# A change to a kernel

A Trainium2 kernel in raw Bass. Each change is traced through the code before it is run; then its result is given, and at the end why.

## The inputs

From the reference program:

~~~python
kernel_name = 'mk_xattn_seq_d4_seqx_r4_6a656a'
~~~

The reference program's inputs, by name, type and shape:

~~~text
x: float32 [16, 256, 256]
ctx_1024: float32 [16, 120, 256]
itok_BxS_0_255: int32 [16, 256]
mask_BxS2_bf1: bool [16, 120]
L0_xattn_Wq: float32 [256, 256]
L0_xattn_Wk: float32 [256, 256]
L0_xattn_Wv: float32 [256, 256]
L0_xattn_Wo: float32 [256, 256]
L0_xattn_g_q: float32 [256]
L0_xattn_g_c: float32 [256]
L0_xattn_g_out: float32 [256]
L1_xattn_gamma_q: float32 [256]
L1_xattn_gamma_kv: float32 [256]
L1_xattn_Wq: float32 [256, 256]
L1_xattn_Wk: float32 [256, 256]
L1_xattn_Wv: float32 [256, 256]
L1_xattn_Wo: float32 [256, 256]
L2_xattn_w_qkv: float32 [768, 256]
L2_xattn_w_sa_out: float32 [256, 256]
L2_xattn_g1: float32 [256]
L2_xattn_b1: float32 [256]
L2_xattn_wq: float32 [256, 256]
L2_xattn_wk: float32 [256, 256]
L2_xattn_wv: float32 [256, 256]
L2_xattn_w_ca_out: float32 [256, 256]
L2_xattn_g2: float32 [256]
L2_xattn_b2: float32 [256]
L2_xattn_w_ff1: float32 [1024, 256]
L2_xattn_b_ff1: float32 [1024]
L2_xattn_w_ff2: float32 [256, 1024]
L2_xattn_b_ff2: float32 [256]
L2_xattn_g3: float32 [256]
L2_xattn_b3: float32 [256]
L3_xattn_W_Q: float32 [256, 1024]
L3_xattn_W_K: float32 [256, 1024]
L3_xattn_W_V: float32 [256, 1024]
L3_xattn_W_O: float32 [1024, 256]
~~~

## The kernel

This version passes the check below. Parts that the changes do not touch are left out, as marked.

~~~python
from contextlib import ExitStack
import concourse.bass as bass
from concourse import mybir
F32 = mybir.dt.float32
BF16 = mybir.dt.bfloat16
U8 = mybir.dt.uint8
I32 = mybir.dt.int32
ALU = mybir.AluOpType
ACT = mybir.ActivationFunctionType
AX = mybir.AxisListType
B, T, D, C, H = 16, 256, 256, 120, 16
P = 128
KT_ = D // P
HD = D // H
F = 1024
# ... lines 16 to 18 left out
RING = 4
BIG = float(2 ** 100)
EPS_OF = [1e-6, 1e-6, 1.1920929e-07, 1.1920929e-07, 1e-5, 1e-5]
DEN0, DEN1 = 1e-30, 1e-6
# ... lines 23 to 30 stand in the diff
    "km": (0, 0, 0.0), "S": (0, 1, 0.85), "E": (0, 0, 0.0), "N": (0, 0, 0.0), "T": (1, 0, 0.55), "PV": (0, 1, 0.6),
    "OTT": (0, 1, 0.3), "ONT": (1, 0, 0.55), "OUT": (0, 1, 1.8), "outnorm": (0, 0, 0.2),
    "ckv": (2, 0, 1.9), "cout": (0, 0, 0.0), "cin": (0, 0, 0.0), "ckT": (0, 1, 0.3),
# ... lines 34 to 74 left out
def sequence_steps():
    s = [("load", "0", 0), ("masks", "0", 0), ("cnorm", "0", 0), ("xnorm", "0", 0), ("cT", "0", 0), ("k", "0", 0),
         ("xT", "0", 0), ("v", "0", 0), ("q", "0", 0)]
    s += attention("0")
    s += [("outnorm", "0", 0), ("k", "1", 0), ("v", "1", 0), ("xnorm", "1", 0), ("ckv", "C", 0), ("cout", "C", 0),
          ("xT", "1", 0), ("q", "1", 0)]
    s += attention("1")
    s += [("cin", "C", 0), ("xT", "S", 0), ("qkv", "S", 0), ("sout", "S", 0), ("sin", "S", 0), ("qpT", "S", 0),
          ("kpT", "S", 0)]
    s += attention("S")
    s += [("ln", "S", 0), ("ckT", "C", 0), ("xT", "C", 0), ("qc", "C", 0), ("qout", "C", 0), ("qin", "C", 0),
          ("qpT", "C", 0)]
    s += attention("C")
    s += [("ln", "C", 0), ("k3", "3", 0), ("v3", "3", 0), ("xT", "F", 0), ("f1", "F", 0), ("f2", "F", 0), ("ln", "F", 0),
          ("xT", "3", 0), ("q3", "3", 0)]
    s += attention("3")
# ... lines 91 to 113 stand in the diff
            return stack.enter_context(nc.sbuf_tensor(name, shape, dt))
        def two(name, shape, dt=F32):
            return [sb(f"{name}{s}", shape, dt) for s in range(2)]
        def sem(name):
            return stack.enter_context(nc.semaphore(name))
        def sem2(name):
            return [sem(f"{name}{s}") for s in range(2)]
        W = sb("W", [P, WCOLS])
        COLS = sb("COLS", [P, 16])
        ROW = sb("ROW", [P, len(ROWS), D])
        ID = sb("ID", [P, P])
        IDB = sb("IDB", [P, P], BF16)
# ... lines 126 to 132 stand in the diff
        KEY = sb("KEY", [P, 1])
        KEYI = sb("KEYI", [P, 1], I32)
        X = two("X", [P, 2, D])
# ... lines 136 to 138 left out
        KT = two("KT", [P, M3, C])
# ... lines 140 to 156 left out
        VAR = two("VAR", [P, 2])
        BN = two("BN", [P, 2, 6])
        MV = two("MV", [P, 2, 2])
        IDX = two("IDX", [C, T], I32)
# ... lines 161 to 171 stand in the diff
        loaded = sem2("loaded")
        masks_ready = sem2("masks_ready")
        square_done = sem2("square_done")
        rstd_ready = sem2("rstd_ready")
        cn_ready = sem2("cn_ready")
        xn_ready = sem2("xn_ready")
        km_ready = sem2("km_ready")
        exp_done = sem2("exp_done")
        recip_ready = sem2("recip_ready")
        p_scaled = sem2("p_scaled")
        moments = sem2("moments")
        x_ready = sem2("x_ready")
        yb_ready = sem2("yb_ready")
        bounced_out = sem2("bounced_out")
# ... lines 186 to 194 stand in the diff
            at += w
        def weight(name, width):
# ... lines 197 to 213 left out
        def pv(s, block):
            return VS[s] if block == "S" else VA[s]
        def by_position(s, t, n):
# ... lines 217 to 243 stand in the diff
                        sp.dma_start(MCOL[s][:, :], mask[bass.ds(n, 1), :].rearrange("a n -> n a")).then_inc(loaded[s], 16)
                        sp.dma_start(X[s][:, :, :], x[bass.ds(n, 1)].rearrange("a (t p) c -> p (a t) c", p=P))\
# ... lines 246 to 268 stand in the diff
                                             by_position(s, t, T)[k * P:(k + 1) * P]).then_inc(self_in[s], 16)
                        for k in range(2):
# ... lines 271 to 293 stand in the diff
            gp.iota(KEYI[:, :], pattern=[[0, 1]], base=0, channel_multiplier=-1).then_inc(pool, 1)
            gp.wait_ge(pool, 5)
            gp.affine_select(out=ID[:, :], in_=ID[:, :], compare_op=ALU.not_equal, fill=1.0, base=0,
                             pattern=[[-1, P]], channel_multiplier=1).then_inc(pool, 1)
            gp.affine_select(out=CAUSAL[:, :], in_=CAUSAL[:, :], compare_op=ALU.is_ge, fill=-BIG, base=0,
                             pattern=[[-1, P]], channel_multiplier=1).then_inc(consts, 1)
# ... lines 300 to 303 left out
            gp.wait_ge(pool, 8)
            gp.affine_select(out=HM[:, :], in_=HM[:, :], compare_op=ALU.is_gt, fill=0.0, base=HD,
                             pattern=[[HD, 8]], channel_multiplier=-1).then_inc(consts, 1)
            gp.affine_select(out=HM3[:, :], in_=HM3[:, :], compare_op=ALU.is_gt, fill=0.0, base=D3,
                             pattern=[[D3, 2]], channel_multiplier=-1).then_inc(consts, 1)
            gp.tensor_copy(IDB[:, :], ID[:, :]).then_inc(consts, 1)
            gp.tensor_copy(KEY[:, :], KEYI[:, :]).then_inc(consts, 1)
# ... lines 311 to 360 stand in the diff
                            src = KT[s][:, 2 * i:2 * i + 2, None, :].to_broadcast([P, 2, 2, n])
                            sel = HM3[:, None, :, None].to_broadcast([P, 2, 2, n])
                        else:
                            dst = KM[s][:, i % 2, 0:4 * n].rearrange("p (h n) -> p h n", h=4)
                            src = kt(s, blk)[:, i // 2:i // 2 + 1, :].to_broadcast([P, 4, n])
# ... lines 366 to 391 stand in the diff
                        for t in range(2):
# ... lines 393 to 403 stand in the diff
                    if st.name == "cT":
                        b = bank(a).rearrange("p (j n) -> p j n", n=P)
# ... lines 406 to 408 left out
                        ins.then_inc(a_empty, 1)
# ... lines 410 to 412 left out
                        ins.then_inc(a_empty, 1)
                    if st.name == "xT":
                        b = bank(a).rearrange("p (k n) -> p k n", n=T)
                        if blk in "01":
# ... lines 417 to 419 left out
                            ins.then_inc(a_empty, 1)
                        else:
                            act.activation(XT[s][:, :, :], b, ACT.Copy).then_inc(a_empty, 1)
                    if st.name == "q" or st.name == "qpT":
                        b = bank(a).rearrange("p (k n) -> p k n", n=T)
                        act.activation(QT[s][:, :, :], b, ACT.Copy).then_inc(a_empty, 1)
                    if st.name == "ONT":
                        b = bank(a).rearrange("p (k n) -> p k n", n=T)
                        act.activation(XT[s][:, :, :], b, ACT.Copy).then_inc(a_empty, 1)
# ... lines 429 to 435 stand in the diff
                            act.activation(VA[s][0:C, :, HD], ONEF[0:C, :], ACT.Copy)
                            act.activation(VA[s][0:C, :, 0:HD], b, ACT.Copy).then_inc(a_empty, 1)
                    if st.name == "v3":
                        for j in range(2):
                            b = bank(a + j)
                            act.activation(V3[s][0:C, j, :], b[0:C, :], ACT.Copy).then_inc(a_empty, 1)
                    if st.name == "ckv":
                        for t in range(2):
                            b = bank(a + t)[0:C, 0:D]
                            act.activation(CN[s][:, t, :], b, ACT.Copy).then_inc(a_empty, 1)
# ... lines 446 to 455 left out
                    if st.name == "f1":
                        for j in range(4):
# ... lines 458 to 462 left out
                            ins.then_inc(a_empty, 1)
                    if st.name == "q3":
                        for j in range(4):
                            b = bank(a + j)
                            act.activation(WIDE[s][:, j * 512:(j + 1) * 512], b, ACT.Copy).then_inc(a_empty, 1)
                    if st.name == "PV3":
                        b = bank(a)
# ... lines 470 to 476 stand in the diff
                            dst = PT[s][0:C, g % 2, 2 * half:2 * half + 2, 0:2, :].rearrange("p h q n -> p h (q n)")
                            act.activation(dst, PB[s][0:C, i % RING, :].rearrange("p (h n) -> p h n", h=2), ACT.Square,
                                           scale=0.25).then_inc(exp_done[s], 1)
                        else:
                            act.activation(p, p, ACT.Exp, scale=0.125 if blk == "3" else 0.25).then_inc(exp_done[s], 1)
                    if st.name == "T":
# ... lines 483 to 485 left out
                        if blk == "S" and qt == 1:
                            dst = PT[s][:, g % 2, 2 * half:2 * half + 2, 1:3, :].rearrange("p h t n -> p h (t n)")
                            act.activation(dst, b.rearrange("p (h n) -> p h n", h=2), ACT.Copy).then_inc(a_empty, 1)
                        else:
                            act.activation(PT[s][0:n, g % 2, :, qt, :], b.rearrange("p (h n) -> p h n", h=4), ACT.Copy)\
# ... lines 491 to 534 stand in the diff
                        dve.tensor_scalar(BAND[s][:, :], BAND[s][:, :], 1.0, None, ALU.is_le).then_inc(masks_ready[s], 1)
                    if st.name == "k" or st.name == "ckT":
                        b = bank(d).rearrange("p (k n) -> p k n", n=T)[:, :, 0:C]
                        dve.tensor_copy(KT[s][:, 0:2, :], b).then_inc(d_empty, 1)
                    if st.name == "kpT":
                        b = bank(d).rearrange("p (k n) -> p k n", n=T)
                        dve.tensor_copy(kt(s, "S"), b).then_inc(d_empty, 1)
                    if st.name == "k3":
                        for j in range(2):
                            b = bank(d + j)[:, 0:4 * C].rearrange("p (m n) -> p m n", m=4)
                            dve.tensor_copy(KT[s][:, 4 * j:4 * j + 4, :], b).then_inc(d_empty, 1)
                    if st.name == "S":
# ... lines 547 to 553 stand in the diff
                                    scalar=0.0, in1=BAND[s][:, :], op0=ALU.max, op1=ALU.mult)
                            ins.then_inc(d_empty, 1)
                        else:
# ... lines 557 to 560 left out
                            own(dve.tensor_reduce(NM[s][:, i % RING, 0:nh], b, AX.X, ALU.max, negate=True))
                            dve.tensor_tensor(PB[s][:, i % RING, 0:nh * n].rearrange("p (h n) -> p h n", h=nh), b,
# ... lines 563 to 569 stand in the diff
                    if st.name == "PV":
                        b = bank(d)[:, 0:T]
                        dve.tensor_copy(OT[s][:, i % 2, :], b).then_inc(d_empty, 1)
                    if st.name == "OTT":
# ... lines 574 to 577 left out
                        dve.tensor_tensor(XN[s][:, :, i * 64:(i + 1) * 64].rearrange("p t (h c) -> p t h c", h=4),
                                          b[:, :, :, 0:HD], REC[s][:, i, :, :, None].to_broadcast([P, 2, 4, HD]),
                                          ALU.mult).then_inc(d_empty, 1)
                    if st.name in ("OUT", "OUT3"):
# ... lines 582 to 608 stand in the diff
                                                        RSTD[s][:, t:t + 1], ALU.subtract, ALU.mult)
                            ins.then_inc(x_ready[s], 1)
                        else:
# ... lines 612 to 616 left out
                            for t in range(2):
                                ins = dve.scalar_tensor_tensor(out=X[s][:, t, :], in0=X[s][:, t, :],
# ... lines 619 to 636 stand in the diff
                def bank_d(d, *data):
                    pe.wait_ge(d_empty, it * ND + max([d + 1, *data]))
                    return PD[:, d % RING, :]
                def after_a(*counts):
                    pe.wait_ge(a_empty, it * NA + max(counts))
                def after_d(count):
                    pe.wait_ge(d_empty, it * ND + count)
                def product(out, lhs, rhs):
# ... lines 645 to 654 stand in the diff
                            ins = pe.transpose(b[:, j * P:j * P + C], src, ID[0:C, 0:C])
# ... lines 656 to 658 left out
                            ins = pe.transpose(b[:, j * P:j * P + C], CN[s][:, 1, j * P:(j + 1) * P], ID[0:C, 0:C])
# ... lines 660 to 673 stand in the diff
                                ins = pe.transpose(b[:, k * T + t * P:k * T + (t + 1) * P], src[:, t, k * P:(k + 1) * P], ID[:, :])
                        ins.then_inc(a_full, 1)
                    if st.name == "k":
# ... lines 677 to 682 left out
                        ins.then_inc(d_full, 1)
# ... lines 684 to 699 left out
                    if st.name == "qkv":
                        for t in range(2):
                            b = bank_a(a + t, by_a("xT", blk, 0, s))
                            product(b, [XT[s][:, k, t * P:(t + 1) * P] for k in range(2)],
                                    [WQKV[:, k, 0:2 * D] for k in range(2)]).then_inc(a_full, 1)
# ... lines 705 to 714 left out
                        ins.then_inc(a_full, 1)
# ... lines 716 to 731 stand in the diff
                        ins.then_inc(d_full, 1)
                    if st.name == "S":
                        g, qt, half = units(blk)[i]
                        if i == 0:
                            if blk == "3":
                                after_a(by_a("q3", "3", 0, s, 4))
# ... lines 738 to 753 stand in the diff
                                ins = pe.matmul(b[0:C, j * T:(j + 1) * T], KM[s][:, g % 2, h * C:(h + 1) * C],
# ... lines 755 to 760 left out
                        else:
# ... lines 762 to 767 left out
                            else:
                                pe.matmul(b.rearrange("p (h n) -> p h n", h=2), q, k[:, 2 * half:2 * half + 2, :],
                                          start=True, stop=False)
                                ins = pe.matmul(b.rearrange("p (h n) -> p h n", h=2)[:, :, P:T], IDB[:, :],
                                                CAUSAL[:, None, :].to_broadcast([P, 2, P]), start=False, stop=True)
                        ins.then_inc(d_full, 1)
# ... lines 774 to 782 stand in the diff
                            ins = pe.transpose(b[0:n, j * P:(j + 1) * P], PB[s][:, i % RING, j * n:(j + 1) * n], ID[:, :])
# ... lines 784 to 790 stand in the diff
                        if blk == "3":
# ... lines 792 to 840 left out
                    if st.name == "f2" or st.name == "OUT3":
# ... lines 842 to 851 left out
                        ins.then_inc(d_full, 1)
                    if st.name == "k3":
                        for j in range(2):
# ... lines 855 to 859 left out
                            ins.then_inc(d_full, 1)
                    if st.name == "v3":
                        for j in range(2):
# ... lines 863 to 870 stand in the diff
    from concourse.bass_utils import run_bass_kernel_spmd as run
# ... lines 872 to 881 left out
    wall = np.ascontiguousarray(np.concatenate([tiles(w) for w in parts], axis=1))
    cols = np.ascontiguousarray(np.concatenate(
        [v[n].reshape(-1, P).T for n in (L0 + "g_q", L0 + "g_c", L1 + "gamma_q", L1 + "gamma_kv", L2 + "b_ff1")], axis=1))
    rows = np.stack([v[n] for n in (L0 + "g_out", L2 + "g1", L2 + "b1", L2 + "g2", L2 + "b2", L2 + "b_ff2", L2 + "g3",
# ... lines 886 to 896 left out
~~~

## The check

Each version is built for the chip and then run in the instruction-level simulator with its race detector on. The run must end, and the outputs must be finite and agree with the reference within bounds. A version can fail by a data race, a semaphore race, a deadlock, NaN or inf, wrong values, a read of memory that it has not written, or a refusal by the build. The simulator fills memory that was never written with NaN and refuses most reads of bytes that still belong to an earlier tile.

## Change 1, to the kernel above

~~~diff
--- before.py
+++ after.py
@@ -23,8 +23,10 @@
 WIDTHS = [("q0", 512), ("k0", 512), ("v0", 512), ("o0", 512), ("q1", 512), ("k1", 512), ("v1", 512), ("o1", 512),
           ("qkv", 1536), ("so", 512), ("qc", 512), ("kvc", 1024), ("co", 512), ("f1", 2048), ("f2", 2048),
           ("Q3", 2048), ("K3", 2048), ("V3", 2048), ("O3", 2048)]
+BLOCK_WIDTHS = [("0", 2048), ("1", 2048), ("S", 2048), ("C", 2048), ("F", 4096), ("3", 8192)]
 WCOLS = sum(w for _, w in WIDTHS)
 ROWS = ["g_out", "g1", "b1", "g2", "b2", "b_ff2", "g3", "b3"]
+SPLIT_AT = ("ln", "S", 0)
 COST = {
     "load": (0, 0, 0.0), "masks": (0, 0, 0.0), "cnorm": (0, 0, 0.0), "cT": (2, 0, 0.9),
     "xnorm": (0, 0, 0.2), "xT": (1, 0, 0.6), "k": (0, 1, 0.9), "v": (1, 0, 0.9), "q": (1, 0, 1.8),
@@ -91,23 +93,55 @@
     s += [("ln", "3", 0), ("store", "3", 0)]
     return s
 class Step:
-    def __init__(self, name, block, i, slot, a, d):
-        self.name, self.block, self.i, self.slot, self.a, self.d = name, block, i, slot, a, d
-def merged_order(lag):
-    seq = sequence_steps()
-    at, clock, order, a, d = [0, 0], [0.0, float(lag)], [], 0, 0
-    while min(at) < len(seq):
-        s = 0 if at[1] == len(seq) or (at[0] < len(seq) and clock[0] <= clock[1]) else 1
-        name, block, i = seq[at[s]]
-        na, nd, cost = COST[name]
-        order.append(Step(name, block, i, s, a, d))
-        a, d = a + na, d + nd
-        clock[s] += cost
+    def __init__(self, name, block, i, slot, back, a, d):
+        self.name, self.block, self.i, self.slot, self.back, self.a, self.d = name, block, i, slot, back, a, d
+SEQUENCE = sequence_steps()
+SPLIT = SEQUENCE.index(SPLIT_AT)
+SECOND_HALF = set(SEQUENCE[SPLIT:])
+NA, ND = 2 * sum(COST[x[0]][0] for x in SEQUENCE), 2 * sum(COST[x[0]][1] for x in SEQUENCE)
+assert NA % RING == 0 and ND % RING == 0
+def merged():
+    lists = [[(x, 0, 0) for x in SEQUENCE], [(x, 1, 1) for x in SEQUENCE[SPLIT:]] + [(x, 1, 0) for x in SEQUENCE[:SPLIT]]]
+    at, clock, order = [0, 0], [0.0, 0.0], []
+    while at != [len(x) for x in lists]:
+        s = 0 if at[1] == len(lists[1]) or (at[0] < len(lists[0]) and clock[0] <= clock[1]) else 1
+        order.append(lists[s][at[s]])
+        clock[s] += COST[lists[s][at[s]][0][0]][2]
         at[s] += 1
-    return order, a, d
-ORDER, NA, ND = merged_order(14.0)
-assert NA % RING == 0 and ND % RING == 0
-FIND = {(x.name, x.block, x.i, x.slot): x for x in ORDER}
+    return order
+def numbered(order, a, d):
+    steps = []
+    for (name, block, i), slot, back in order:
+        steps.append(Step(name, block, i, slot, back, a, d))
+        a, d = a + COST[name][0], d + COST[name][1]
+    return steps, a, d
+FIRST, A1, D1 = numbered([x for x in merged() if not x[2]], 0, 0)
+LOOP, _, _ = numbered(merged(), A1, D1)
+LAST, _, _ = numbered([x for x in merged() if x[2]], A1, D1)
+PASSES = B // 2
+def table(steps):
+    found = {}
+    for x in LOOP:
+        if x.slot == 1 and not x.back:
+            found[x.name, x.block, x.i, 1, 1] = (x.a - NA, x.d - ND)
+    for x in steps:
+        found[x.name, x.block, x.i, x.slot, x.back] = (x.a, x.d)
+    return found
+VEC_OWN = {"masks": 2, "S": 1, "N": 1, "OTT": 2, "ln": 4,
+           ("S", "1"): 0, ("ln", "3"): 2}
+POOL_OWN = {"cnorm": 1, "xnorm": 1, "outnorm": 1, "ln": 1}
+def own_before(own):
+    before, n = {}, 0
+    for x in SEQUENCE:
+        before[x] = n
+        n += own.get(x[:2], own.get(x[0], 0))
+    return before, n
+VEC_BEFORE, VEC_N = own_before(VEC_OWN)
+POOL_BEFORE, POOL_N = own_before(POOL_OWN)
+SQUARE_NO = {("cnorm", "0"): 1, ("xnorm", "0"): 2, ("outnorm", "0"): 3, ("xnorm", "1"): 4}
+LN_NO = {"S": 1, "C": 2, "F": 3, "3": 4}
+GROUP_NO = {"0": 0, "1": 4, "S": 8, "C": 12, "3": 16}
+EXP_NO = {"0": 0, "1": 8, "S": 16, "C": 28, "3": 36}
 def build(nc, x, ctx, idx, mask, wall, cols, rows, scratch, out):
     with ExitStack() as stack:
         def sb(name, shape, dt=F32):
@@ -126,7 +160,7 @@
         CAUSAL = sb("CAUSAL", [P, P], BF16)
         HM = sb("HM", [P, 8])
         HM3 = sb("HM3", [P, 2])
-        ONEB = sb("ONEB", [1, P], BF16)
+        TOP = sb("TOP", [P, P], BF16)
         ONEF = sb("ONEF", [P, H])
         NHALF = sb("NHALF", [P, 2])
         EPS = sb("EPS", [P, len(EPS_OF)])
@@ -161,11 +195,12 @@
         BAND = two("BAND", [C, T])
         MROW = two("MROW", [1, C], U8)
         MCOL = two("MCOL", [C, 1], U8)
-        BIAS = two("BIAS", [1, C], BF16)
+        BIAS = two("BIAS", [P, C], BF16)
         MASK = two("MASK", [C, 1])
         PA = stack.enter_context(nc.psum_tensor("PA", [P, RING, 512], F32))
         PD = stack.enter_context(nc.psum_tensor("PD", [P, RING, 512], F32))
-        weights_in = sem("weights_in")
+        weights_in = {blk: sem(f"weights_in_{blk}") for blk, _ in BLOCK_WIDTHS}
+        vectors_in = sem("vectors_in")
         consts = sem("consts")
         a_full, d_full = sem("a_full"), sem("d_full")
         a_empty, d_empty = sem("a_empty"), sem("d_empty")
@@ -186,9 +221,12 @@
         self_in, ckv_in, qc_in = sem2("self_in"), sem2("ckv_in"), sem2("qc_in")
         stored = sem2("stored")
         slot_free = sem2("slot_free")
+        sync_turns = sem("sync_turns")
         stats_done = sem("stats_done")
         vec = sem("vec")
         pool = sem("pool")
+        vec_own = sem2("vec_own")
+        var_ready = sem2("var_ready")
         offsets, at = {}, 0
         for name, w in WIDTHS:
             offsets[name] = (at, w)
@@ -217,27 +255,24 @@
             flat = scratch[s, t].rearrange("n c -> (n c)")[0:n * D]
             return flat.rearrange("(h n d) -> n h d", h=H, d=HD)
         block = stack.enter_context(nc.Block())
-        class Nth:
-            def __init__(self, it):
-                self.it, self.n = it, {}
-            def __call__(self, semaphore, per, unit=1):
-                k = self.n.get(id(semaphore), 0) + 1
-                self.n[id(semaphore)] = k
-                assert k <= per, (semaphore, k, per)
-                return self.it * (per * unit) + k * unit
         N_LOAD, N_KM, N_EXP, N_L3 = 5, 5 * G, 8 * 4 + 12, 8
+        def three_passes(eng, steps_of):
+            steps_of(FIRST, 0, [0, 0], 0)
+            own = [eng.alloc_register(f"pass_of_slot{s}") for s in range(2)]
+            with eng.Fori(0, PASSES - 1) as it:
+                for r in own:
+                    eng.reg_mov(r, it)
+                steps_of(LOOP, it, [eng.snap(r) for r in own], 1)
+            steps_of(LAST, PASSES - 1, [PASSES - 1] * 2, 1)
         @block.sync
         def _(sp):
-            for a, b in ((0, 2048), (2048, 4096), (4096, 6144), (6144, 8192), (8192, 12288), (12288, 16384), (16384, WCOLS)):
-                if a == 0:
-                    sp.dma_start(COLS[:, :], cols).then_inc(weights_in, 16)
-                    sp.dma_start(ROW[:, :, :], rows.rearrange("(a r) c -> a r c", a=1).to_broadcast([P, len(ROWS), D]))\
-                      .then_inc(weights_in, 16)
-                sp.dma_start(W[:, a:b], wall[:, a:b]).then_inc(weights_in, 16)
-            with sp.Fori(0, B // 2) as it:
-                nth = Nth(it)
-                for st in ORDER:
-                    s, n = st.slot, it * 2 + st.slot
+            def steps_of(steps, it, turn, before):
+                found = table(steps)
+                def seq(per, k):
+                    return turn[st.slot] * per + (k + (before - st.back) * per)
+                for st in steps:
+                    s = st.slot
+                    n = it * 2 + (s + 2 * (before - st.back))
                     if st.name == "load":
                         sp.dma_start(CX[s][:, :], ctx[bass.ds(n, 1)].rearrange("a n c -> (a n) c")).then_inc(loaded[s], 16)
                         sp.dma_start(MROW[s][:, :], mask[bass.ds(n, 1), :]).then_inc(loaded[s], 16)
@@ -246,23 +281,24 @@
                           .then_inc(loaded[s], 16)
                         sp.dma_start(IDX[s][:, :], idx[bass.ds(n, 1), :].to_broadcast([C, T])).then_inc(loaded[s], 16)
                     if st.name == "cout":
-                        sp.wait_ge(a_empty, it * NA + FIND["ckv", "C", 0, s].a + 2 + RING)
+                        sp.wait_ge(a_empty, it * NA + found["ckv", "C", 0, s, st.back][0] + 2 + RING)
                         for t in range(2):
                             sp.dma_start(scratch[s, 3 + t, 0:C, :], CN[s][:, t, :]).then_inc(bounced_out[s], 16)
                     if st.name == "cin":
-                        sp.wait_ge(d_full, it * ND + FIND["OUT", "1", 0, s].d + 1)
-                        sp.wait_ge(bounced_out[s], it * 96 + 32)
+                        sp.wait_ge(d_full, it * ND + found["OUT", "1", 0, s, st.back][1] + 1)
+                        sp.sem_inc(sync_turns, 1)
+                        sp.wait_ge(bounced_out[s], seq(96, 32))
                         sp.dma_start(KP[s][:, :].rearrange("p (h d) -> p h d", d=HD), by_position(s, 3, C))\
                           .then_inc(ckv_in[s], 16)
                         sp.dma_start(VA[s][0:C, :, 0:HD], by_position(s, 4, C)).then_inc(ckv_in[s], 16)
                     if st.name == "sout":
-                        sp.wait_ge(a_empty, it * NA + FIND["qkv", "S", 0, s].a + 3 + RING)
+                        sp.wait_ge(a_empty, it * NA + found["qkv", "S", 0, s, st.back][0] + 3 + RING)
                         for t in range(3):
                             src = WIDE[s][:, 0:6 * D].rearrange("p (k t c) -> p k t c", k=2, t=3)[:, :, t, :]
                             sp.dma_start(scratch[s, t].rearrange("(k p) c -> p k c", p=P), src)\
                               .then_inc(bounced_out[s], 16)
                     if st.name == "sin":
-                        sp.wait_ge(bounced_out[s], it * 96 + 80)
+                        sp.wait_ge(bounced_out[s], seq(96, 80))
                         for t, dst in ((0, XT[s]), (1, XN[s])):
                             for k in range(2):
                                 sp.dma_start(dst[:, k, :].rearrange("p (h d) -> p h d", d=HD),
@@ -271,23 +307,26 @@
                             sp.dma_start(VS[s][:, k, :, 0:HD], by_position(s, 2, T)[k * P:(k + 1) * P])\
                               .then_inc(self_in[s], 16)
                     if st.name == "qout":
-                        sp.wait_ge(a_empty, it * NA + FIND["qc", "C", 0, s].a + 1 + RING)
+                        sp.wait_ge(a_empty, it * NA + found["qc", "C", 0, s, st.back][0] + 1 + RING)
                         sp.dma_start(scratch[s, 0].rearrange("(k p) c -> p k c", p=P),
                                      WIDE[s][:, 0:2 * D].rearrange("p (k c) -> p k c", k=2)).then_inc(bounced_out[s], 16)
                     if st.name == "qin":
-                        sp.wait_ge(bounced_out[s], it * 96 + 96)
+                        sp.wait_ge(bounced_out[s], seq(96, 96))
                         for k in range(2):
                             sp.dma_start(XT[s][:, k, :].rearrange("p (h d) -> p h d", d=HD),
                                          by_position(s, 0, T)[k * P:(k + 1) * P]).then_inc(qc_in[s], 16)
                     if st.name == "store":
-                        sp.wait_ge(x_ready[s], it * 5 + 5)
+                        sp.wait_ge(x_ready[s], seq(5, 5))
+                        sp.sem_inc(sync_turns, 1)
                         sp.dma_start(out[bass.ds(n, 1)].rearrange("a (t p) c -> p (a t) c", p=P), XN[s][:, :, :])\
                           .then_inc(stored[s], 16)
-                        sp.wait_ge(stored[s], it * 16 + 16)
+                        sp.wait_ge(stored[s], seq(16, 16))
                         sp.sem_inc(slot_free[s], 1)
+            three_passes(sp, steps_of)
         @block.gpsimd
         def _(gp):
             gp.memset(ID[:, :], 0.0).then_inc(pool, 1)
+            gp.memset(TOP[:, :], 0.0)
             gp.memset(CAUSAL[:, :], 0.0).then_inc(pool, 1)
             gp.memset(HM[:, :], 1.0).then_inc(pool, 1)
             gp.memset(HM3[:, :], 1.0).then_inc(pool, 1)
@@ -311,50 +350,47 @@
             gp.memset(NHALF[:, :], -0.5).then_inc(consts, 1)
             for j, eps in enumerate(EPS_OF):
                 gp.memset(EPS[:, j:j + 1], eps)
-            gp.memset(ONEB[:, :], 1.0).then_inc(consts, 1)
+            gp.memset(TOP[0:1, :], 1.0).then_inc(consts, 1)
             gp.memset(ONEF[:, :], 1.0).then_inc(consts, 1)
             gp.wait_ge(consts, 8)
-            with gp.Fori(0, B // 2) as it:
-                nth = Nth(it)
-                base = 8
-                steps_in_pass = [0]
-                def own(ins):
-                    steps_in_pass[0] += 1
-                    ins.then_inc(pool, 1)
-                    gp.wait_ge(pool, it * POOL_N + base + steps_in_pass[0])
+            def steps_of(steps, it, turn, before):
+                found = table(steps)
+                def seq(per, k):
+                    return turn[st.slot] * per + (k + (before - st.back) * per)
                 def rstd(s, n, src, eps):
                     w = src.shape[-1]
-                    own(gp.tensor_tensor(VAR[s][0:n, 0:w], src, EPS[0:n, eps:eps + w], ALU.add))
+                    gp.tensor_tensor(VAR[s][0:n, 0:w], src, EPS[0:n, eps:eps + w], ALU.add).then_inc(var_ready[s], 1)
+                    gp.wait_ge(var_ready[s], seq(POOL_N, POOL_BEFORE[st.name, st.block, st.i] + 1))
                     gp.tensor_tensor(RSTD[s][0:n, 0:w], VAR[s][0:n, 0:w], NHALF[0:n, 0:w], ALU.pow)\
                       .then_inc(rstd_ready[s], 1)
-                for st in ORDER:
+                for st in steps:
                     s, blk, i = st.slot, st.block, st.i
                     if st.name == "cnorm":
-                        gp.wait_ge(square_done[s], nth(square_done[s], 4))
+                        gp.wait_ge(square_done[s], seq(4, SQUARE_NO[st.name, blk]))
                         rstd(s, C, SS[s][0:C, 0:1].to_broadcast([C, 2]), 1)
                     if st.name == "xnorm":
-                        gp.wait_ge(square_done[s], nth(square_done[s], 4))
+                        gp.wait_ge(square_done[s], seq(4, SQUARE_NO[st.name, blk]))
                         if blk == "0":
-                            gp.wait_ge(cn_ready[s], nth(cn_ready[s], 1))
+                            gp.wait_ge(cn_ready[s], seq(1, 1))
                         rstd(s, P, SS[s][:, 2:4], 0 if blk == "0" else 2)
                     if st.name == "outnorm":
-                        gp.wait_ge(square_done[s], nth(square_done[s], 4))
+                        gp.wait_ge(square_done[s], seq(4, SQUARE_NO[st.name, blk]))
                         rstd(s, P, SS[s][:, 2:4], 0)
                     if st.name == "ln":
-                        gp.wait_ge(moments[s], nth(moments[s], 4))
+                        gp.wait_ge(moments[s], seq(4, LN_NO[blk]))
                         rstd(s, P, MV[s][:, :, 1:2].rearrange("p a b -> p (a b)"), 4)
                         if blk == "C":
-                            gp.wait_ge(x_ready[s], it * 5 + 3)
+                            gp.wait_ge(x_ready[s], seq(5, 3))
                             gp.tensor_tensor(XN[s][:, :, :], X[s][:, :, :],
                                              ROW[:, ROWS.index("b_ff2"):ROWS.index("b_ff2") + 1, :].to_broadcast([P, 2, D]),
                                              ALU.add).then_inc(yb_ready[s], 1)
                     if st.name == "km":
                         if i >= 2:
                             last = max(n for n, u in enumerate(units(blk)) if u[0] == i - 2)
-                            gp.wait_ge(d_full, it * ND + FIND["S", blk, last, s].d + 1)
+                            gp.wait_ge(d_full, it * ND + found["S", blk, last, s, st.back][1] + 1)
                         if i == 0:
-                            src = FIND[{"0": "k", "1": "k", "S": "kpT", "C": "ckT", "3": "k3"}[blk], blk, 0, s]
-                            gp.wait_ge(d_empty, it * ND + src.d + (2 if blk == "3" else 1) + RING)
+                            src = found[{"0": "k", "1": "k", "S": "kpT", "C": "ckT", "3": "k3"}[blk], blk, 0, s, st.back][1]
+                            gp.wait_ge(d_empty, it * ND + src + (2 if blk == "3" else 1) + RING)
                         n = keys(blk)
                         if blk == "3":
                             dst = KM[s][:, i % 2, 0:4 * n].rearrange("p (m h n) -> p m h n", m=2, h=2)
@@ -366,26 +402,36 @@
                             sel = HM[:, (i % 2) * 4:(i % 2) * 4 + 4, None].to_broadcast([P, 4, n])
                         gp.tensor_tensor(dst, src, sel, ALU.mult).then_inc(km_ready[s], 1)
                     if st.name == "N":
-                        gp.wait_ge(recip_ready[s], nth(recip_ready[s], N_L3))
+                        gp.wait_ge(recip_ready[s], seq(N_L3, i + 1))
                         p = PB[s][:, i % RING, 0:4 * C].rearrange("p (h n) -> p h n", h=4)
                         gp.tensor_tensor(p, p, REC[s][:, i % RING, 0, :, None].to_broadcast([P, 4, C]), ALU.mult)\
                           .then_inc(p_scaled[s], 1)
-                assert steps_in_pass[0] == POOL_N, steps_in_pass
+            three_passes(gp, steps_of)
         @block.scalar
         def _(act):
+            act.dma_start(COLS[:, :], cols).then_inc(vectors_in, 16)
+            at = 0
+            for blk, width in BLOCK_WIDTHS:
+                act.dma_start(W[:, at:at + width], wall[:, at:at + width]).then_inc(weights_in[blk], 16)
+                at += width
+                if blk == "0":
+                    act.dma_start(ROW[:, :, :], rows.rearrange("(a r) c -> a r c", a=1).to_broadcast([P, len(ROWS), D]))\
+                       .then_inc(vectors_in, 16)
             act.sem_inc(a_empty, RING)
-            act.wait_ge(weights_in, 16 * 9)
+            act.wait_ge(vectors_in, 32)
             act.wait_ge(consts, 8)
             act.wait_ge(vec, 6)
-            with act.Fori(0, B // 2) as it:
-                nth = Nth(it)
+            def steps_of(steps, it, turn, before):
+                found = table(steps)
+                def seq(per, k):
+                    return turn[st.slot] * per + (k + (before - st.back) * per)
                 def bank(a):
                     act.wait_ge(a_full, it * NA + a + 1)
                     return PA[:, a % RING, :]
-                for st in ORDER:
+                for st in steps:
                     s, blk, i, a = st.slot, st.block, st.i, st.a
                     if st.name == "cnorm":
-                        act.wait_ge(loaded[s], it * (16 * N_LOAD) + 16 * N_LOAD)
+                        act.wait_ge(loaded[s], seq(16 * N_LOAD, 16 * N_LOAD))
                         act.activation(CN[s][:, 0, :], CX[s][:, :], ACT.Square, scale=1 / 16, accum_out=SS[s][0:C, 0:1])\
                            .then_inc(square_done[s], 1)
                     if st.name == "xnorm" and blk == "0":
@@ -393,11 +439,11 @@
                             ins = act.activation(XN[s][:, t, :], X[s][:, t, :], ACT.Square, scale=1 / 16,
                                                  accum_out=SS[s][:, 2 + t:3 + t])
                         ins.then_inc(square_done[s], 1)
-                        act.wait_ge(rstd_ready[s], it * 8 + 1)
+                        act.wait_ge(rstd_ready[s], seq(8, 1))
                         act.activation(CN[s][:, 0, :], CX[s][:, :], ACT.Copy, scale=RSTD[s][0:C, 0:1])
                         act.activation(CN[s][:, 1, :], CX[s][:, :], ACT.Copy, scale=RSTD[s][0:C, 1:2])\
                            .then_inc(cn_ready[s], 1)
-                        act.wait_ge(rstd_ready[s], it * 8 + 2)
+                        act.wait_ge(rstd_ready[s], seq(8, 2))
                         for t in range(2):
                             ins = act.activation(XN[s][:, t, :], X[s][:, t, :], ACT.Copy, scale=RSTD[s][:, t:t + 1])
                         ins.then_inc(xn_ready[s], 1)
@@ -429,7 +475,7 @@
                     if st.name == "v":
                         b = bank(a)[0:C, 0:D].rearrange("p (h d) -> p h d", d=HD)
                         if blk == "0":
-                            act.wait_ge(masks_ready[s], nth(masks_ready[s], 1))
+                            act.wait_ge(masks_ready[s], seq(1, 1))
                             act.activation(VA[s][0:C, :, HD], ONEF[0:C, :], ACT.Copy, scale=MASK[s][:, 0:1])
                             act.activation(VA[s][0:C, :, 0:HD], b, ACT.Copy, scale=MASK[s][:, 0:1]).then_inc(a_empty, 1)
                         else:
@@ -470,7 +516,7 @@
                         act.activation(WIDE[s][:, i * 512:(i + 1) * 512], b, ACT.Copy).then_inc(a_empty, 1)
                     if st.name == "E":
                         g, qt, half = units(blk)[i]
-                        act.wait_ge(d_empty, it * ND + FIND["S", blk, i, s].d + 1 + RING)
+                        act.wait_ge(d_empty, it * ND + found["S", blk, i, s, st.back][1] + 1 + RING)
                         n = 4 * C if blk in "0C3" else 512
                         p = PB[s][:, i % RING, 0:n]
                         if blk == "1":
@@ -491,44 +537,48 @@
                                .then_inc(a_empty, 1)
                     if st.name == "xnorm" and blk == "1" or st.name == "outnorm":
                         if st.name == "xnorm":
-                            act.wait_ge(x_ready[s], nth(x_ready[s], 5))
-                        else:
-                            act.wait_ge(d_empty, it * ND + FIND["OUT", "0", 0, s].d + 1 + RING)
+                            act.wait_ge(x_ready[s], seq(5, 1))
+                        else:
+                            act.wait_ge(d_empty, it * ND + found["OUT", "0", 0, s, st.back][1] + 1 + RING)
                         for t in range(2):
                             ins = act.activation(XN[s][:, t, :], X[s][:, t, :], ACT.Square, scale=1 / 16,
                                                  accum_out=SS[s][:, 2 + t:3 + t])
                         ins.then_inc(square_done[s], 1)
                         if st.name == "xnorm":
-                            act.wait_ge(rstd_ready[s], it * 8 + 4)
+                            act.wait_ge(rstd_ready[s], seq(8, 4))
                             for t in range(2):
                                 ins = act.activation(XN[s][:, t, :], X[s][:, t, :], ACT.Copy, scale=RSTD[s][:, t:t + 1])
                             ins.then_inc(xn_ready[s], 1)
+            three_passes(act, steps_of)
         @block.vector
         def _(dve):
             dve.sem_inc(d_empty, RING)
             for s in range(2):
                 dve.memset(VA[s][:, :, :], 0.0).then_inc(vec, 1)
+                dve.memset(BIAS[s][:, :], 0.0)
                 dve.memset(VS[s][:, :, :, :], 0.0).then_inc(vec, 1)
-            dve.wait_ge(weights_in, 16 * 9)
+            dve.wait_ge(vectors_in, 32)
             dve.wait_ge(consts, 8)
             dve.wait_ge(vec, 4)
             for s in range(2):
                 dve.memset(VS[s][:, :, :, HD], 1.0).then_inc(vec, 1)
-            with dve.Fori(0, B // 2) as it:
-                nth = Nth(it)
-                steps_in_pass = [0]
+            def steps_of(steps, it, turn, before):
+                found = table(steps)
+                def seq(per, k):
+                    return turn[st.slot] * per + (k + (before - st.back) * per)
                 def own(ins):
-                    steps_in_pass[0] += 1
-                    ins.then_inc(vec, 1)
-                    dve.wait_ge(vec, it * VEC_N + 6 + steps_in_pass[0])
+                    count[0] += 1
+                    ins.then_inc(vec_own[s], 1)
+                    dve.wait_ge(vec_own[s], seq(VEC_N, count[0]))
                 def bank(d):
                     dve.wait_ge(d_full, it * ND + d + 1)
                     return PD[:, d % RING, :]
-                for st in ORDER:
+                for st in steps:
                     s, blk, i, d = st.slot, st.block, st.i, st.d
+                    count = [VEC_BEFORE[st.name, blk, i]]
                     if st.name == "masks":
-                        dve.wait_ge(loaded[s], it * (16 * N_LOAD) + 16 * N_LOAD)
-                        dve.tensor_scalar(BIAS[s][:, :], MROW[s][:, :], -1.0, BIG, ALU.add, ALU.mult)
+                        dve.wait_ge(loaded[s], seq(16 * N_LOAD, 16 * N_LOAD))
+                        dve.tensor_scalar(BIAS[s][0:1, :], MROW[s][:, :], -1.0, BIG, ALU.add, ALU.mult)
                         dve.tensor_copy(MASK[s][:, :], MCOL[s][:, :])
                         own(dve.tensor_scalar(BAND[s][:, :], IDX[s][:, :], KEY[0:C, 0:1], None, ALU.add))
                         own(dve.tensor_tensor(BAND[s][:, :], BAND[s][:, :], BAND[s][:, :], ALU.mult))
@@ -547,7 +597,7 @@
                         b = bank(d)
                         if blk == "1":
                             if i == 0:
-                                dve.wait_ge(masks_ready[s], nth(masks_ready[s], 1))
+                                dve.wait_ge(masks_ready[s], seq(1, 1))
                             for h in range(2):
                                 ins = dve.scalar_tensor_tensor(
                                     out=PB[s][0:C, i % RING, h * T:(h + 1) * T], in0=b[0:C, h * T:(h + 1) * T],
@@ -563,7 +613,7 @@
                                               NM[s][:, i % RING, 0:nh, None].to_broadcast([P, nh, n]), ALU.add)\
                                .then_inc(d_empty, 1)
                     if st.name == "N":
-                        dve.wait_ge(exp_done[s], it * N_EXP + 36 + i + 1)
+                        dve.wait_ge(exp_done[s], seq(N_EXP, 36 + i + 1))
                         own(dve.tensor_reduce(SUM[s][:, i % RING, 0, :],
                                               PB[s][:, i % RING, 0:4 * C].rearrange("p (h n) -> p h n", h=4), AX.X, ALU.add))
                         dve.reciprocal(REC[s][:, i % RING, 0, :], SUM[s][:, i % RING, 0, :]).then_inc(recip_ready[s], 1)
@@ -582,27 +632,26 @@
                         b = bank(d).rearrange("p (t c) -> p t c", t=2)
                         dve.tensor_tensor(X[s][:, :, :], b, X[s][:, :, :], ALU.add).then_inc(d_empty, 1)
                     if st.name == "f2":
-                        dve.wait_ge(yb_ready[s], nth(yb_ready[s], 1))
+                        dve.wait_ge(yb_ready[s], seq(1, 1))
                         b = bank(d).rearrange("p (t c) -> p t c", t=2)
                         dve.tensor_tensor(X[s][:, :, :], b, XN[s][:, :, :], ALU.add).then_inc(d_empty, 1)
                     if st.name == "outnorm":
-                        dve.wait_ge(rstd_ready[s], it * 8 + 3)
+                        dve.wait_ge(rstd_ready[s], seq(8, 3))
                         for t in range(2):
                             ins = dve.scalar_tensor_tensor(out=X[s][:, t, :], in0=X[s][:, t, :], scalar=RSTD[s][:, t:t + 1],
                                                            in1=row("g_out"), op0=ALU.mult, op1=ALU.mult)
                         ins.then_inc(x_ready[s], 1)
                     if st.name == "ln":
-                        src = FIND[{"S": ("OUT", "S"), "C": ("OUT", "C"), "F": ("f2", "F"), "3": ("OUT3", "3")}[blk]
-                                   + (0, s)]
-                        dve.wait_ge(d_empty, it * ND + src.d + 1 + RING)
+                        src = found[{"S": "OUT", "C": "OUT", "F": "f2", "3": "OUT3"}[blk], blk, 0, s, st.back][1]
+                        dve.wait_ge(d_empty, it * ND + src + 1 + RING)
                         for t in range(2):
                             own(dve.bn_stats(BN[s][:, t, :], X[s][:, t, :]))
                         dve.sem_inc(stats_done, 1)
                         for t in range(2):
                             ins = dve.bn_aggr(MV[s][:, t, :], BN[s][:, t, :])
                         ins.then_inc(moments[s], 1)
-                        dve.wait_ge(rstd_ready[s], it * 8 + {"S": 5, "C": 6, "F": 7, "3": 8}[blk])
-                        dve.wait_ge(moments[s], nth(moments[s], 4))
+                        dve.wait_ge(rstd_ready[s], seq(8, 4 + LN_NO[blk]))
+                        dve.wait_ge(moments[s], seq(4, LN_NO[blk]))
                         if blk == "3":
                             for t in range(2):
                                 ins = dve.tensor_scalar(XN[s][:, t, :], X[s][:, t, :], MV[s][:, t, 0:1],
@@ -619,18 +668,19 @@
                                                                scalar=RSTD[s][:, t:t + 1], in1=row(shift),
                                                                op0=ALU.mult, op1=ALU.add)
                             ins.then_inc(x_ready[s], 1)
-                assert steps_in_pass[0] == VEC_N, steps_in_pass
+            three_passes(dve, steps_of)
         @block.tensor
         def _(pe):
-            pe.wait_ge(weights_in, 16 * 9)
             pe.wait_ge(consts, 8)
             pe.wait_ge(vec, 6)
-            with pe.Fori(0, B // 2) as it:
-                nth = Nth(it)
+            def steps_of(steps, it, turn, before):
+                found = table(steps)
+                def seq(per, k):
+                    return turn[st.slot] * per + (k + (before - st.back) * per)
                 def by_a(name, blk, i, s, k=1):
-                    return FIND[name, blk, i, s].a + k + RING
+                    return found[name, blk, i, s, st.back][0] + k + RING
                 def by_d(name, blk, i, s, k=1):
-                    return FIND[name, blk, i, s].d + k + RING
+                    return found[name, blk, i, s, st.back][1] + k + RING
                 def bank_a(a, *data):
                     pe.wait_ge(a_empty, it * NA + max([a + 1, *data]))
                     return PA[:, a % RING, :]
@@ -645,10 +695,14 @@
                     for k in range(len(lhs)):
                         ins = pe.matmul(out, lhs[k], rhs[k], start=(k == 0), stop=(k == len(lhs) - 1))
                     return ins
-                for st in ORDER:
+                waited = set()
+                for st in steps:
                     s, blk, i, a, d = st.slot, st.block, st.i, st.a, st.d
+                    if steps is FIRST and blk not in waited:
+                        pe.wait_ge(weights_in[blk], 16)
+                        waited.add(blk)
                     if st.name == "cT":
-                        pe.wait_ge(cn_ready[s], nth(cn_ready[s], 1))
+                        pe.wait_ge(cn_ready[s], seq(1, 1))
                         b = bank_a(a)
                         for j in range(4):
                             src = CX[s][:, (j % 2) * P:(j % 2 + 1) * P] if j < 2 else CN[s][:, 0, (j % 2) * P:(j % 2 + 1) * P]
@@ -660,14 +714,14 @@
                         ins.then_inc(a_full, 1)
                     if st.name == "xT":
                         if blk in "01":
-                            pe.wait_ge(xn_ready[s], nth(xn_ready[s], 2))
+                            pe.wait_ge(xn_ready[s], seq(2, 1 + (blk == "1")))
                             src = XN[s]
                         else:
                             src = X[s]
                             if blk == "S":
                                 after_d(by_d("OUT", "1", 0, s))
                             else:
-                                pe.wait_ge(x_ready[s], it * 5 + {"C": 2, "F": 3, "3": 4}[blk])
+                                pe.wait_ge(x_ready[s], seq(5, {"C": 2, "F": 3, "3": 4}[blk]))
                         b = bank_a(a)
                         for k in range(2):
                             for t in range(2):
@@ -716,16 +770,16 @@
                     if st.name == "qpT" or st.name == "kpT":
                         if st.name == "qpT":
                             if blk == "S":
-                                pe.wait_ge(self_in[s], it * 96 + 96)
+                                pe.wait_ge(self_in[s], seq(96, 96))
                             else:
-                                pe.wait_ge(qc_in[s], it * 32 + 32)
+                                pe.wait_ge(qc_in[s], seq(32, 32))
                         src, b = (XT[s], bank_a(a)) if st.name == "qpT" else (XN[s], bank_d(d))
                         for m in range(2):
                             for t in range(2):
                                 ins = pe.transpose(b[:, m * T + t * P:m * T + (t + 1) * P], src[:, t, m * P:(m + 1) * P], ID[:, :])
                         ins.then_inc(a_full if st.name == "qpT" else d_full, 1)
                     if st.name == "ckT":
-                        pe.wait_ge(ckv_in[s], it * 32 + 32)
+                        pe.wait_ge(ckv_in[s], seq(32, 32))
                         b = bank_d(d)
                         for m in range(2):
                             ins = pe.transpose(b[:, m * T:m * T + C], KP[s][:, m * P:(m + 1) * P], ID[0:C, 0:C])
@@ -738,16 +792,16 @@
                             else:
                                 after_a(by_a("q" if blk in "01" else "qpT", blk, 0, s))
                         if i == 0 or units(blk)[i - 1][0] != g:
-                            pe.wait_ge(km_ready[s], nth(km_ready[s], N_KM))
+                            pe.wait_ge(km_ready[s], seq(N_KM, GROUP_NO[blk] + g + 1))
                         b = bank_d(d)
                         if blk in "0C":
                             if blk == "0" and i == 0:
-                                pe.wait_ge(masks_ready[s], nth(masks_ready[s], 1))
+                                pe.wait_ge(masks_ready[s], seq(1, 1))
                             ins = pe.matmul(b[:, 0:4 * C], QT[s][:, g // 2, qt * P:(qt + 1) * P], KM[s][:, g % 2, 0:4 * C],
                                             start=True, stop=(blk == "C"))
                             if blk == "0":
-                                ins = pe.matmul(b[:, 0:4 * C].rearrange("p (h n) -> p h n", h=4), ONEB[:, :],
-                                                BIAS[s][:, None, :].to_broadcast([1, 4, C]), start=False, stop=True)
+                                ins = pe.matmul(b[:, 0:4 * C].rearrange("p (h n) -> p h n", h=4), TOP[:, :],
+                                                BIAS[s][:, None, :].to_broadcast([P, 4, C]), start=False, stop=True)
                         elif blk == "1":
                             for j in range(2):
                                 h = 2 * half + j
@@ -774,9 +828,9 @@
                     if st.name == "T":
                         g, qt, half = units(blk)[i]
                         if blk == "3":
-                            pe.wait_ge(p_scaled[s], nth(p_scaled[s], N_L3))
-                        else:
-                            pe.wait_ge(exp_done[s], it * N_EXP + {"0": 0, "S": 16, "C": 28}[blk] + i + 1)
+                            pe.wait_ge(p_scaled[s], seq(N_L3, i + 1))
+                        else:
+                            pe.wait_ge(exp_done[s], seq(N_EXP, EXP_NO[blk] + i + 1))
                         n = P if blk == "S" else C
                         b = bank_a(a)
                         for j in range(4):
@@ -784,7 +838,7 @@
                         ins.then_inc(a_full, 1)
                     if st.name in ("PV", "PV3"):
                         if blk == "1":
-                            pe.wait_ge(exp_done[s], it * N_EXP + 8 + 2 * i + 2)
+                            pe.wait_ge(exp_done[s], seq(N_EXP, 8 + 2 * i + 2))
                             ready = [by_a("v", blk, 0, s)]
                         else:
                             ready = [by_a("T", blk, max(n for n, u in enumerate(units(blk)) if u[0] == i), s)]
@@ -863,8 +917,7 @@
                             b = bank_a(a + j)
                             product(b[0:C, :], [CT[s][:, k, :] for k in range(2)],
                                     [W3V[:, k, j * 512:(j + 1) * 512] for k in range(2)]).then_inc(a_full, 1)
-POOL_N = 2 * (1 + 3 + 4)
-VEC_N = 2 * (2 + 8 + 12 + 8 + 8 + 8 + 4 * 8 + 4 * 2 + 3 * 2)
+            three_passes(pe, steps_of)
 def kernel(**inputs):
     import numpy as np
     import concourse.bacc as bacc
~~~

### Trace

1. Hunks in order.
 - Constants: adds `BLOCK_WIDTHS` and `SPLIT_AT`.
 - Schedule: `merged_order`, `FIND` and `Nth` give way to `FIRST`, `LOOP`, `LAST`, `table` and explicit ordinals.
 - Buffers: `ONEB` [1,P] becomes `TOP` [P,P]; `BIAS` becomes [P,C].
 - Semaphores: `weights_in` per block, `vectors_in`, `sync_turns`, `vec_own`, `var_ready`.
 - sync: weight loads removed, waits through `seq`, `n` recomputed.
 - gpsimd: `TOP` memsets, `var_ready`.
 - scalar: issues the weight, `COLS` and `ROW` DMAs.
 - vector: `BIAS` memset, `vec_own`.
 - tensor: per-block weight waits, bias matmul over 128 rows.

2. Batch indices. `n = it * 2 + (s + 2 * (before - st.back))`. FIRST gives 0 and 1. In LOOP at it=0, slot 0 gives 2, slot 1 back=1 gives 1 (finishing batch 1) and slot 1 back=0 gives 3. At it=3 they are 8, 7, 9; at it=6 they are 14, 13, 15. LAST has it=7, slot 1, back=1: n=15. Every batch is loaded once and stored once, and none exceeds 15.

3. Ordinals. `seq` is turn*per + k + (before-back)*per. Slot 0 runs sequence 0 in FIRST, then it+1, so 1..7. Slot 1's second half runs sequence it (0..6) in LOOP and 7 in LAST, where turn is 7 and before-back is 0. Its first half runs 0, then 1..7. The registers are set from `it` at the top of each trip and become values through `snap`, so they are not stale.

4. Do the PSUM counters stay continuous? FIRST uses 0..A1-1. LOOP starts at A1 and emits every step once, NA banks per trip. LAST starts at 7*NA+A1. NA is divisible by RING, so `a % RING` is the same physical bank each trip even if A1 is not a multiple of 4. For a, `bank_a` needs RING + emptied >= a+1, hence the bank's former user is gone. D follows the same arithmetic.

5. Does a back=1 step find its first-half producer? `ln S` on slot 1 looks up `found["OUT","S",0,1,1]`, which `table` fills with `x.d - ND`. For it>=1 that is the preceding trip's number. At it=0 the producer sits in FIRST. List 1 puts all back=1 steps before all back=0 steps, so everything after this producer in LOOP is a step that FIRST also contains, in the same order. FIRST ends at D1 and LOOP at D1+ND, so the number in FIRST equals `x.d - ND` exactly. LAST with it=7 names the number from trip 6. Closed for A and D.

6. Fixed ordinals against the sequence. Squares: cnorm, xnorm 0, outnorm, xnorm 1 are 1..4. `rstd_ready`: those four, then ln S, C, F, 3 as 5..8, matching `4 + LN_NO`. `x_ready`: outnorm 1, ln 2..5. Exp counts are 8, 8, 12, 8, 8, so starts 0, 8, 16, 28, 36 and total 44, the value of `N_EXP`. km starts 0, 4, 8, 12, 16 with G=4. `xn_ready` is 1 then 2.

7. Own counts. `VEC_OWN` per slot: masks 2; S 8+12+8+8=36; N 8; OTT 16*2=32; ln 4*3+2=14; sum 92. The removed constant is 2+8+12+8+8+8+32+8+6=92 per slot. `("S","1"): 0` matches the branch without `own`. Pool: 1+2+1+4=8, against 16 for two slots before. `count` restarts at `VEC_BEFORE` each step, so each wait asks exactly for the increment just attached.

8. Weights. Block widths: 4*512; 4*512; 1536+512; 512+1024+512; 4096; 4*2048. The sum is 20480 = `WCOLS` and each boundary agrees with `WIDTHS`. Could PE read weights early? `ckv` carries block C and uses kvc, which lies in C's range. `if steps is FIRST and blk not in waited` waits 16 at the first step of each block, and slot 0 meets all six blocks in FIRST. Each semaphore has one DMA, so 16 is that DMA's full count. Two DMAs share `vectors_in`, but scalar and vector wait for the whole 32. The Trainium skill's DMA page says that only the full count shows landed data, and both waits satisfy it. Whether an omitted line on another engine reads W cannot be seen; the printed uses are matmuls.

9. `TOP`. The zero memset has no increment. Could it land after, or beside, the row-0 memset? It lies between the ID and CAUSAL memsets, and `gp.wait_ge(pool, 5)` needs CAUSAL's increment. The GPSIMD page of the Trainium skill says each core starts N+1 after its own share of N and an instruction completes when all eight cores have; CAUSAL's completion therefore covers TOP's zeros on every core. The row-0 write comes after that wait. It carries the increment the `ONEB` memset had, so `consts` still reaches 8. `pool` still receives its five before that wait.

10. `BIAS`. The full memset precedes the VS memset of the same loop trip, whose increment is covered by `dve.wait_ge(vec, 4)`; PE waits `vec` 6. The mask row is written to `BIAS[s][0:1, :]`, and `masks_ready` follows it on the same in-order engine. Rows 1..127 are 0 in both operands, so the 128-row product is 1*bias from row 0, finite everywhere. Both operands are bf16 in SBUF and start at partition 0. Space is unchanged, since a [1,N] tensor already reserved its bytes on all partitions.

11. Can a load overwrite live slot data? Slot 1's load is now mid-list, but after its own store, because back=1 steps precede back=0 in the list. The sync engine waits `x_ready` 5 and then `stored`, and only then issues the load. `x_ready` 5 comes after OUT3's evacuation, hence after PE's last reads. Loads feed `loaded`, on which scalar and vector wait before overwriting CN, BIAS or BAND. Scratch areas are indexed by slot; PE waits `ckv_in`, `self_in` and `qc_in` before the work leading to the store.

12. Could the new interleaving make engines wait in a circle? All five walk the same lists. Within `ln`, vector signals `moments`, gpsimd answers `rstd_ready`, vector signals `x_ready` 3, and gpsimd answers `yb_ready` used later by f2. No wait names a step later in the list. `sync_turns` is never waited on.

13. Do slots share anything that the old lag protected? Working buffers carry `[s]`; the rest is constants and PSUM rings, closed in step 4. WAR reuse of KM: km 0 waits for the copied k product, which PE issued after the preceding block's S matmuls of the slot; i>=2 waits on `found["S", ...]` of its own back value. Those orders are within a slot and unchanged. Omitted PE and scalar lines cannot be checked.

14. Weighing. No fault was found. The riskiest access is slot 1's `ln S` at it=0, which reads a result of FIRST through `x.d - ND`; the equal suffix in step 5 closes it. The remaining doubt is in omitted lines and in whether the builder accepts the register forms. The forecast is a pass.

Verdict before the run: it passes the check (chance of passing: 83 in 100).

### Result

The version passed the check.

## Why change 1 passed

A near version deadlocked:

~~~text
DeadlockException: Deadlock detected!
simulate(): machine quiescent with 8 timeline(s) still parked — deadlock:
  Core 0: PL waits for an instruction of its own.
  The program has branches, so an instruction said to be still to come may never run.
  Core 0: PL is stuck at I-471 (TensorTensor, kernel.py:363): var_ready0 (Sem156) is 9 and must be >= 10. PL I-465 (TensorTensor, kernel.py:361) adds 1 on each pass of its loop, and PL is stuck in that loop at I-471; 7 more instructions would add to it.
[cut]
~~~

From that version to this one:

~~~diff
--- before.py
+++ after.py
@@ -128,5 +128,6 @@
         found[x.name, x.block, x.i, x.slot, x.back] = (x.a, x.d)
     return found
-VEC_OWN = {"masks": 2, "S": 1, "N": 1, "OTT": 2, "ln": 4}
+VEC_OWN = {"masks": 2, "S": 1, "N": 1, "OTT": 2, "ln": 4,
+           ("S", "1"): 0, ("ln", "3"): 2}
 POOL_OWN = {"cnorm": 1, "xnorm": 1, "outnorm": 1, "ln": 1}
 def own_before(own):
@@ -134,5 +135,5 @@
     for x in SEQUENCE:
         before[x] = n
-        n += 0 if x[:2] == ("S", "1") else 2 if x[:2] == ("ln", "3") else own.get(x[0], 0)
+        n += own.get(x[:2], own.get(x[0], 0))
     return before, n
 VEC_BEFORE, VEC_N = own_before(VEC_OWN)
~~~

The easiest place to break is the per-sequence own count, now a stride inside every wait on `vec_own` and `var_ready`. `seq(POOL_N, POOL_BEFORE[...] + 1)` only works if `POOL_N` equals the increments Pool makes on `var_ready[s]` in one sequence. `rstd` adds one each for cnorm, two xnorm, outnorm and four ln: 8. Here `own.get(x[:2], own.get(x[0], 0))` looks exceptions up in the table it is given, so `("ln", "3"): 2` touches only `VEC_OWN`. Vector gets 2+36+8+32+14 = 92, the old per-slot figure.

The near version put `2 if x[:2] == ("ln", "3")` into the function shared by both tables. Pool's ln 3 then counted as 2 and `POOL_N` became 9. Slot 0's first sequence makes 8 increments. Its second cnorm makes the ninth and waits for 9 + 1 = 10. The message says exactly this: `var_ready0` is 9 and must be >= 10, with Pool stuck at the `TensorTensor` after the one that increments. In the first sequence the extra count sits after the last ln, so nothing shows.

The deciding rule, that a wait's stride must equal the increments made, comes from the code, and the message confirms it. The removed kernel kept Pool safe with the separate `POOL_N = 2 * (1 + 3 + 4)` and an assert on `steps_in_pass`.

On a chip. No chip run of this version is shown, and a pass in the simulator leaves that open.

The trace in hindsight. The forecast was right. Step 7 decided it: Pool 1+2+1+4 = 8 and vector 92 both recount correctly, and Pool's 8 is the number the near version got wrong. It did not spell out that the fallback lookup keeps vector's `("ln", "3")` entry away from Pool. Step 14 named a different riskiest place, the `x.d - ND` lookup, which step 5 closes properly. Steps 8 and 13 rested partly on left-out PE and scalar lines, and step 6 on G=4, whose definition is not printed. The pass settles the doubt in step 14 about the builder accepting the register forms.

To carry over. When cumulative waits use a per-sequence stride computed by one helper for several engines, recount each engine's increments separately, and check that an exception meant for one engine's table does not enter another's; test the first wait of the second sequence.
